# A change to a kernel

A Trainium2 kernel in raw Bass. Each change is traced through the code before it is run; then its result is given, and at the end why.

## The inputs

The reference program's inputs, by name, type and shape:

~~~text
L0_attn_x: float32 [1, 2048, 128]
L0_attn_wq: float32 [128, 128]
L0_attn_w_down: float32 [128, 64]
L0_attn_wk_up: float32 [64, 128]
L0_attn_wv_up: float32 [64, 128]
L0_attn_wo: float32 [128, 128]
L0_ffn_in_proj_w: float32 [384, 128]
L0_ffn_in_proj_b: float32 [384]
L0_ffn_out_proj_w: float32 [128, 128]
L0_ffn_out_proj_b: float32 [128]
L0_ffn_ln1_g: float32 [128]
L0_ffn_ln1_b: float32 [128]
L0_ffn_ln2_g: float32 [128]
L0_ffn_ln2_b: float32 [128]
L0_ffn_wg: float32 [128, 8]
L0_ffn_w1: float32 [8, 128, 512]
L0_ffn_b1: float32 [8, 512]
L0_ffn_w2: float32 [8, 512, 128]
L0_ffn_b2: float32 [8, 128]
~~~

## The kernel

This version passes the check below. Parts that the changes do not touch are left out, as marked.

~~~python
from contextlib import ExitStack
import numpy as np
import concourse.bass as bass
from concourse import mybir
from concourse.alu_op_type import AluOpType as ALU
ACT = mybir.ActivationFunctionType
# ... lines 7 to 12 stand in the diff
T = S // P
G = 4
GT = T // G
GW = GT * P
E = 8
FF = 512
FC = FF // P
CAP = S // E
H = 16
HD = D // H
NG = 4
GH = H // NG
PAGE = 32
# ... lines 26 to 31 stand in the diff
SHIFT_ROW = len(Q_PIECE) * HD
MASK_ROW = P - PAGES
VC = 32
def score_banks():
    banks = []
    for c in range(G):
        for j in range(GT * c):
            banks += [[(h, j, GW * c, GW, 0)] for h in range(GH)]
        j, q = GT * c, GW * c
        banks += [[(h, j, q, 4 * P, 0)] for h in range(GH)]
        banks += [[(h, j + 1, q + P, 3 * P, 0), (h, j + 3, q + 3 * P, P, 3 * P)] for h in range(GH)]
        banks += [[(h, j + 2, q + 2 * P, 2 * P, 0), (h + 1, j + 2, q + 2 * P, 2 * P, 2 * P)]
                  for h in range(0, GH, 2)]
    return banks
BANKS = score_banks()
SETS = 2
NE = SETS * len(BANKS) // 2
NB = SETS * len(BANKS) // 4
EB = 3
# ... lines 51 to 58 left out
def build(nc, a, out):
    with ExitStack() as ctx:
        def sb(name, shape, dt=F32):
            return ctx.enter_context(nc.sbuf_tensor(name, shape, dt))
        def sem(name):
            return ctx.enter_context(nc.semaphore(name))
        ps = ctx.enter_context(nc.psum_tensor("ps", [P, 8, 512], F32))
        ident = sb("ident", [P, P])
# ... lines 67 to 69 left out
        neg_half = sb("neg_half", [P, GT])
# ... lines 71 to 74 left out
        wg = sb("wg", [P, E])
        w12 = sb("w12", [P, E * D])
        b12 = sb("b12", [P, D])
        b12_big = sb("b12_big", [P, T, D])
        wqo = sb("wqo", [P, 2, D])
        wdu = sb("wdu", [64, 3, D])
        wkv = sb("wkv", [P, 2, D])
        wsw = sb("wsw", [P, 2, D])
        x_tm = sb("x_tm", [P, T, D])
        trio = sb("trio", [P, 3 * S])
        xT = trio[:, 0:S]
        sin = trio[:, S:2 * S]
        cos = trio[:, 2 * S:3 * S]
        attn_tm = trio[:, 2 * S:3 * S].rearrange("p (t d) -> p t d", d=D)
        stats = sb("stats", [P, T, 6])
        mv = sb("mv", [P, T, 2])
        var_eps = sb("var_eps", [P, T])
        rstd = sb("rstd", [P, T])
        row_max = sb("row_max", [P, T])
        row_sum = sb("row_sum", [P, T])
        row_pick = sb("row_pick", [P, T])
        gate = sb("gate", [P, T])
        pick_bf = sb("pick_bf", [P, T * E], BF16)
        pick = sb("pick", [P, T, E])
        coefT = sb("coefT", [P, P])
        arena = sb("arena", [P, 14336])
# ... lines 101 to 107 stand in the diff
        expo = arena[:, 13952:14080].rearrange("p (t e) -> p t e", e=E)
        coef = arena[:, 14080:14208].rearrange("p (t e) -> p t e", e=E)
        ranked = arena[:, 14208:14336].rearrange("p (t e) -> p t e", e=E)
# ... lines 111 to 118 stand in the diff
        fold = packed[:].rearrange("p a b h n -> p (a b h n)").bitcast(F32)
        w1T = fold[:, 0:4096].rearrange("p (e c d) -> p e c d", e=E, c=FC)
        w2 = fold[:, 4096:8192].rearrange("p (e c d) -> p e c d", e=E, c=FC)
        b1_only = fold[:, 8192:12288].rearrange("p (c e t f) -> p c e t f", c=FC, e=E, t=T)
        b1_t = fold[:, 12288:12320].rearrange("p (c e) -> p c e", c=FC)
        e_is = fold[:, 12416:13440].rearrange("p (e t f) -> p e t f", e=E, t=T)
        b2_rep = fold[:, 13440:13568]
        wv = fold[:, 13568:13696]
        woT = fold[:, 13696:13824]
        bv = fold[:, 13824:13825]
        bv_rep = fold[:, 13952:14080]
        ob_rep = fold[:, 14080:14208]
        v_tm = sb("v_tm", [P, T, D])
# ... lines 132 to 137 stand in the diff
        shift_dram = nc.dram_tensor("shift_dram", [H, S], F32).ap()
        shift3_dram = nc.dram_tensor("shift3_dram", [3, H, S], BF16).ap()
        x_in = [sem(f"x_in{g}") for g in range(G)]
        w_in = [sem(f"w_in{e}") for e in range(E)]
        packed_in = [sem(f"packed_in{s}") for s in range(SETS)]
        const_in, mha_in, fold_in, att_in, rope_in, template_in = (sem(n) for n in
            ("const_in", "mha_in", "fold_in", "att_in", "rope_in", "template_in"))
        prep_pool, prep_dve, prep_act, prep_mm = (sem(n) for n in ("prep_pool", "prep_dve", "prep_act", "prep_mm"))
        ln_part, ln_stats, ln_var, ln_rstd = (sem(n) for n in ("ln_part", "ln_stats", "ln_var", "ln_rstd"))
        normed, turned, copied = sem("normed"), sem("turned"), sem("copied")
        mha_mm, mha_read, logit_mm = sem("mha_mm"), sem("mha_read"), sem("logit_mm")
# ... lines 149 to 162 stand in the diff
        out_mm, stored = sem("out_mm"), sem("stored")
        block = ctx.enter_context(nc.Block())
        def norm_no(n, k):
            return 4 * n + k
        def turn_no(n, k):
            return 4 * n + k
        def cols(g):
            return slice(GW * g, GW * (g + 1))
        def bank_tiles(b):
# ... lines 172 to 178 stand in the diff
            for g in range(G):
# ... lines 180 to 185 stand in the diff
            for dst, src in ((wv, a["wv"]), (woT, a["woT"]), (bv, a["bv"]), (ob_rep, a["ob"].partition_broadcast(P)),
# ... lines 187 to 194 stand in the diff
            for dst, src in ((wqo[:, 0, :], a["wq"]), (wqo[:, 1, :], a["wo"]), (wdu[:, 0, :], a["w_downT"]),
# ... lines 196 to 237 stand in the diff
                sp.wait_ge(x_new, 2 * G + g + 1)
                sp.dma_start(out[cols(g), :].rearrange("(t p) d -> p t d", p=P),
                             x_tm[:, GT * g:GT * (g + 1), :]).then_inc(stored, 16)
            sp.wait_ge(stored, 16 * G)
        @block.gpsimd
        def _(pool):
            def ln_rsqrt(no, g):
                pool.wait_ge(ln_stats, G * no + g + 1)
                pool.tensor_scalar(var_eps[:, GT * g:GT * (g + 1)], mv[:, GT * g:GT * (g + 1), 1], EPS, None, ALU.add).then_inc(ln_var, 1)
                pool.wait_ge(ln_var, G * no + g + 1)
                pool.tensor_tensor(rstd[:, GT * g:GT * (g + 1)], var_eps[:, GT * g:GT * (g + 1)], neg_half[:],
                                   ALU.pow).then_inc(ln_rstd, 1)
            pool.memset(neg_half[:], -0.5).then_inc(prep_pool, 1)
            pool.wait_ge(prep_pool, 1)
            for g in range(G):
                ln_rsqrt(norm_no(0, 0), g)
# ... lines 254 to 260 stand in the diff
                                   e_is.rearrange("p e t f -> p e (t f)"), ALU.mult).then_inc(prep_pool, 1)
            def feed_forward(n):
                if n:
                    for g in range(G):
                        ln_rsqrt(norm_no(n, 0), g)
                pool.wait_ge(prep_pool, 2)
                for g in range(G):
# ... lines 268 to 270 left out
                    pool.tensor_tensor(xb[:, t, :], x_tm[:, t, :], rows_of(lnb[:, 3, :]), ALU.add).then_inc(xb_ready, 1)
                for g in range(G):
                    ln_rsqrt(norm_no(n, 1), g)
                for g in range(G):
                    t = slice(GT * g, GT * (g + 1))
                    pool.wait_ge(normed, G * (3 * n + 1) + g + 1)
                    pool.tensor_tensor(y1[:, t, :], y[:, t, :], rows_of(lnb[:, 0, :]), ALU.mult).then_inc(y1_ready, 1)
                    pool.wait_ge(y1_ready, 2 * (G * n + g) + 1)
                    pool.tensor_tensor(y1[:, t, :], y1[:, t, :], rows_of(lnb[:, 1, :]), ALU.add).then_inc(y1_ready, 1)
                if n == 0:
                    pool.wait_ge(prep_dve, 4)
                    pool.tensor_tensor(b12_big[:], b12[:].unsqueeze(1).to_broadcast([P, T, D]),
                                       tile_is[:].unsqueeze(2).to_broadcast([P, T, D]), ALU.mult).then_inc(prep_pool, 1)
                for t in range(T):
                    k = T * n + t
                    pool.wait_ge(pair_ready, k + 1)
                    if t >= 2:
                        pool.wait_ge(z_ready, k - 1)
                    q = quad[:, t % 2, :]
                    pool.tensor_tensor(q, pair[:, t % 2, 0:2 * D], pair[:, t % 2, 2 * D:4 * D],
                                       ALU.add).then_inc(quad_ready, 1)
                    pool.wait_ge(quad_ready, 2 * k + 1)
                    pool.tensor_tensor(q[:, 0:D], q[:, 0:D], q[:, D:2 * D], ALU.add).then_inc(quad_ready, 1)
                    pool.wait_ge(quad_ready, 2 * k + 2)
                    if t % GT == 0:
                        pool.wait_ge(bias_read, G * n + t // GT + 1)
                    pool.tensor_tensor(y[:, t, :], q[:, 0:D], y1[:, t, :], ALU.add).then_inc(z_ready, 1)
                    if t >= 5 and t % GT == 1:
                        ln_rsqrt(norm_no(n, 2), t // GT - 1)
                ln_rsqrt(norm_no(n, 2), G - 1)
            feed_forward(0)
# ... lines 302 to 313 stand in the diff
                if g >= SETS:
                    pool.wait_ge(pv_done, PB + (g - SETS + 1) * NB // SETS)
                pool.tensor_copy(v_st[:, g % SETS, :, :, 0:HD],
                                 v_tm[:, :, GH * HD * g:GH * HD * (g + 1)].rearrange("p t (h d) -> p t h d", d=HD)
# ... lines 318 to 320 left out
        def _(act):
            def copy_turned(no, g, bank, dst):
                act.wait_ge(turned, G * no + g + 1)
                nc.scalar.activation(dst[:, cols(g)], ps[:, bank, :], ACT.Copy).then_inc(copied, 1)
            def feed_forward(n):
# ... lines 326 to 329 left out
                for g in range(G):
                    act.wait_ge(turned, G * turn_no(n, 1) + g + 1)
                    nc.scalar.activation(y1T[:, cols(g)], ps[:, 4 + g % 2, :], ACT.Identity,
# ... lines 333 to 335 left out
                if n == 0:
                    for b in range(2):
                        act.wait_ge(prep_mm, 3 + b)
                        nc.scalar.activation(w12[:, 512 * b:512 * (b + 1)], ps[:, b, :], ACT.Copy).then_inc(prep_act, 1)
                act.wait_ge(coef_mm, n + 1)
                nc.scalar.activation(coefT[:], ps[:, 2, 0:P], ACT.Copy).then_inc(coefT_ready, 1)
                for t in range(T):
                    k = T * n + t
                    act.wait_ge(expert_mm, k + 1)
                    act.wait_ge(coef_ready, n + 1)
# ... lines 346 to 352 stand in the diff
            feed_forward(0)
            for g in range(G):
                copy_turned(2, g, 6 + g % 2, xT)
            for w in range(2 * G + 1):
                if w < 2 * G:
# ... lines 358 to 363 stand in the diff
                                         ACT.Copy).then_inc(mid_piece, 1)
            for g in range(G):
                act.wait_ge(v_mm, g + 1)
                nc.scalar.activation(v_tm[:, GT * g:GT * (g + 1), :], bank_tiles(g), ACT.Copy).then_inc(v_ready, 1)
            act.sem_inc(exp_done, EB)
            with act.Fori(0, NG // SETS) as i:
                for n in range(NE):
# ... lines 371 to 373 left out
                    src = ps[:, 2 * (n % EB):2 * (n % EB) + 2, :].rearrange("p b n -> p (b n)")
                    nc.scalar.activation(pexp[:, 2 * (n // 2 % PB) + n % 2, :], src, ACT.Exp,
                                         scale=SCALE).then_inc(exp_done, 1)
# ... lines 377 to 380 left out
        def _(dve):
            def ln_stats_of(no, g, src):
                for t in range(GT * g, GT * (g + 1)):
                    ins = dve.bn_stats(stats[:, t, :], src[:, t, :])
# ... lines 385 to 388 left out
                ins.then_inc(ln_stats, 1)
            def normalise(no, turn, g, src, dst):
                dve.wait_ge(ln_stats, G * no + g + 1)
# ... lines 392 to 397 left out
            def feed_forward(n):
# ... lines 399 to 406 left out
                if n == 0:
                    dve.wait_ge(mha_in, 16 * 7)
                    dve.tensor_copy(bv_rep, bv.to_broadcast([P, D])).then_inc(prep_dve, 1)
                    dve.wait_ge(const_in, 16 * SMALL)
                    dve.wait_ge(prep_mm, 2)
                    dve.tensor_tensor(w_mha[:], ps[:, 7, 0:D], ident[:], ALU.add).then_inc(prep_dve, 1)
                    dve.tensor_tensor(b_mha[:], ps[:, 7, D:2 * D], ob_rep, ALU.add).then_inc(prep_dve, 1)
                    dve.wait_ge(prep_dve, 3)
                for g in range(G):
                    t = slice(GT * g, GT * (g + 1))
                    dve.wait_ge(mha_mm, G * n + g + 1)
                    dve.tensor_tensor(y[:, t, :], bank_tiles(2 + g % 2), rows_of(b_mha[:]), ALU.add).then_inc(mha_read, 1)
# ... lines 419 to 422 left out
                lg = ps[:, 6, 0:T * E].rearrange("p (t e) -> p t e", e=E)
                def over_experts(v):
                    return v.unsqueeze(2).to_broadcast([P, T, E])
                dve.wait_ge(logit_mm, G * n + G)
                dve.tensor_reduce(row_max[:], lg, AX, ALU.max).then_inc(route, 1)
                dve.wait_ge(route, 5 * n + 1)
                dve.tensor_tensor(logit, lg, over_experts(row_max[:]), ALU.subtract).then_inc(logit_sub, 1)
                if n == 0:
                    dve.wait_ge(prep_mm, 5)
                    dve.tensor_tensor(b12[:], ps[:, 3, 0:D], b2_rep, ALU.add).then_inc(prep_dve, 1)
                    dve.wait_ge(prep_mm, 6)
                    dve.tensor_copy(wkv[:].rearrange("p a d -> p (a d)"), ps[:, 4, 0:2 * D]).then_inc(prep_dve, 1)
                dve.wait_ge(exp_ready, n + 1)
                dve.tensor_reduce(row_sum[:], expo, AX, ALU.add).then_inc(route, 1)
                dve.scalar_tensor_tensor(ranked, expo, 1.0, rank[:], ALU.is_ge, ALU.mult).then_inc(route, 1)
                dve.wait_ge(route, 5 * n + 3)
                dve.reciprocal(gate[:], row_sum[:]).then_inc(route, 1)
                dve.tensor_reduce(row_pick[:], ranked, AX, ALU.max).then_inc(route, 1)
                dve.wait_ge(route, 5 * n + 5)
                dve.tensor_tensor(pick_bf[:].rearrange("p (t e) -> p t e", e=E), ranked, over_experts(row_pick[:]),
# ... lines 443 to 445 left out
                dve.wait_ge(pick_ready, 2 * n + 2)
                place = ps[:, 7, 0:T * E].rearrange("p (t e) -> p t e", e=E)
                dve.scalar_tensor_tensor(pick[:], place, float(CAP), pick[:], ALU.is_le, ALU.mult).then_inc(z_part, 1)
# ... lines 449 to 462 stand in the diff
                def finish(g):
                    for t in range(GT * g, GT * (g + 1)):
                        ins = dve.scalar_tensor_tensor(y[:, t, :], y[:, t, :], mv[:, t, 0:1], lnb[:, 2, :],
                                                       ALU.subtract, ALU.mult)
                    ins.then_inc(z_part, 1)
                    dve.wait_ge(z_part, n * (1 + G) + 1 + g + 1)
                    dve.wait_ge(ln_rstd, G * norm_no(n, 2) + g + 1)
                    dve.wait_ge(xb_ready, G * n + g + 1)
                    for t in range(GT * g, GT * (g + 1)):
                        ins = dve.scalar_tensor_tensor(x_tm[:, t, :], y[:, t, :], rstd[:, t:t + 1], xb[:, t, :],
                                                       ALU.mult, ALU.add)
                    ins.then_inc(x_new, 1)
                for t in range(T):
                    k, g = T * n + t, t // GT
                    if t % GT == 0:
                        dve.wait_ge(bias_mm, G * n + g + 1)
                        dve.wait_ge(y1_ready, 2 * (G * n + g) + 2)
# ... lines 480 to 498 stand in the diff
            feed_forward(0)
            for g in range(G):
                dve.wait_ge(x_new, g + 1)
                ln_stats_of(norm_no(0, 3), g, x_tm)
            for g in range(G):
                normalise(norm_no(0, 3), 2, g, x_tm, xn)
            dve.wait_ge(att_in, 16 * 5)
            for k, w in enumerate((wqo[:, 0, :], wkv[:, 0, :])):
                even_odd = w.rearrange("p (n two) -> p n two", two=2)
# ... lines 508 to 514 stand in the diff
                    dve.wait_ge(proj_mm, w + 1)
                    if w >= 2:
                        dve.wait_ge(rotated, w - 1)
                    for k, table in enumerate((cos, sin)):
                        dve.tensor_tensor(rope[:, w % 2, k, :], ps[:, 4 * (g % 2) + 2 * side + k, :],
                                          table[:, cols(g)], ALU.mult).then_inc(rope_part, 1)
                if 1 <= w <= 2 * G:
# ... lines 522 to 525 left out
                    dve.tensor_tensor(rope[:, v % 2, 3, :], rope[:, v % 2, 2, :], piece[:, v % 2, 0, cols(v // 2)],
                                      ALU.subtract).then_inc(rest_ready, 1)
                if w >= 2:
                    v = w - 2
# ... lines 530 to 554 stand in the diff
                    for c in range(G):
                        no = i * (SETS * G) + (s * G + c)
                        b = c % OB
                        dve.wait_ge(pv_done, i * NB + (PB + s * (NB // SETS) + CHUNK_END[c] + 1))
                        dve.tensor_copy(o_sb[:, b, :], ps[:, 6 + b, :]).then_inc(o_copied, 1)
                        dve.wait_ge(o_turned, no + 1)
                        turned_o = ps[:, 6 + b, :].rearrange("p (t h v) -> p t h v", h=GH, v=VC)
                        dve.reciprocal(den[:, b, :, :], turned_o[:, :, :, HD]).then_inc(den_ready, 1)
                        dve.wait_ge(den_ready, no + 1)
                        dst = attn_tm[:, GT * c:GT * (c + 1), bass.ds(i * (SETS * GH * HD) + s * GH * HD, GH * HD)]
                        dve.tensor_tensor(dst.rearrange("p t (h d) -> p t h d", d=HD), turned_o[:, :, :, 0:HD],
                                          den[:, b, :, :].unsqueeze(3).to_broadcast([P, GT, GH, HD]),
                                          ALU.mult).then_inc(o_read, 1)
            for g in range(G):
                t = slice(GT * g, GT * (g + 1))
                dve.wait_ge(out_mm, g + 1)
                dve.tensor_tensor(x_tm[:, t, :], x_tm[:, t, :], bank_tiles(2 + g % 2), ALU.add).then_inc(x_new, 1)
            feed_forward(1)
        @block.tensor
        def _(pe):
            def turn(no, g, bank, src, free=None):
# ... lines 576 to 586 left out
            def feed_forward(n):
                if n == 0:
                    pe.wait_ge(const_in, 16 * SMALL)
                for g in range(G + 1):
                    if g < G:
                        turn(turn_no(n, 0), g, g % 2, xn)
                    if g == 0 and n == 0:
                        pe.wait_ge(mha_in, 16 * 7)
                        pe.matmul(ps[:, 7, 0:D], wv, woT, start=True, stop=True).then_inc(prep_mm, 1)
                        pe.wait_ge(prep_dve, 1)
                        pe.matmul(ps[:, 7, D:2 * D], bv_rep, woT, start=True, stop=True).then_inc(prep_mm, 1)
# ... lines 598 to 612 left out
                if n == 0:
                    pe.wait_ge(mha_read, G)
                    pe.wait_ge(prep_pool, 2 + FC)
# ... lines 616 to 628 left out
                    for k in range(2):
                        ins = pe.matmul(ps[:, 4, D * k:D * (k + 1)], wdu[:, 0, :], wdu[:, 1 + k, :], start=True, stop=True)
# ... lines 631 to 634 left out
                pe.matmul(ps[:, 7, 0:T * E], tri_bf[:, 0, :], pick_bf[:], start=True, stop=False)
                for back in range(1, T):
                    ins = pe.matmul(ps[:, 7, E * back:T * E], tri_bf[:, 1, :], pick_bf[:, 0:E * (T - back)],
# ... lines 638 to 640 left out
                pe.transpose(ps[:, 2, 0:P], coef.rearrange("p t e -> p (t e)"), ident[:]).then_inc(coef_mm, 1)
                pe.wait_ge(coefT_ready, n + 1)
                if n == 0:
                    pe.wait_ge(prep_pool, 3 + FC)
                    pe.wait_ge(prep_act, 2)
                    pe.wait_ge(prep_dve, 5)
                for t in range(T):
                    k, g = T * n + t, t // GT
                    if t % GT == 0:
                        if g >= 2:
                            pe.wait_ge(bias_read, G * n + g - 1)
                        for j in range(GT):
                            ins = pe.matmul(ps[:, 6 + g % 2, D * j:D * (j + 1)], coefT[:], b12_big[:, t + j, :],
# ... lines 654 to 660 stand in the diff
                                        w12[:, 512 * b:512 * (b + 1)], start=True, stop=True)
                    ins.then_inc(expert_mm, 1)
            feed_forward(0)
            for g in range(G):
                turn(2, g, 6 + g % 2, xn)
            pe.wait_ge(prep_dve, 9)
            for w in range(2 * G):
                g, side = w // 2, w % 2
                pe.wait_ge(copied, G * 2 + (g + 1 if g == 0 else G))
                if g >= 2:
                    pe.wait_ge(rope_part, 2 * (w - 4) + 2)
                for k, lhs in enumerate(((wqo[:, 0, :], wsw[:, 0, :]), (wkv[:, 0, :], wsw[:, 1, :]))[side]):
                    ins = pe.matmul(ps[:, 4 * (g % 2) + 2 * side + k, :], lhs, xT[:, cols(g)], start=True, stop=True)
                ins.then_inc(proj_mm, 1)
# ... lines 675 to 697 stand in the diff
                    s, first = n // (NE // SETS), 2 * (n % (NE // SETS))
                    if first == 0:
                        pe.wait_ge(packed_in[s], i * (16 * (PACK_DMAS + 1)) + 16 * (PACK_DMAS + 1))
                    pe.wait_ge(exp_done, i * NE + (EB + previous_exp(n) + 1))
                    for b in range(2):
                        for h, j, q, w, col in BANKS[first + b]:
                            ins = pe.matmul(ps[:, 2 * (n % EB) + b, col:col + w], packed[:, s, 1, h, P * j:P * (j + 1)],
                                            packed[:, s, 0, h, q:q + w], start=True, stop=True)
                    ins.then_inc(score_mm, 1)
                def values(m):
                    s, first = m // (NB // SETS), 4 * (m % (NB // SETS))
                    if first == 0:
                        pe.wait_ge(v_staged, i * SETS + s + 2)
                    pe.wait_ge(exp_done, i * NE + (EB + 2 * m + 2))
                    for b in range(4):
                        for h, j, q, w, col in BANKS[first + b]:
                            c = chunk_of((h, j, q, w, col))
                            if j == 0 and h == 0:
                                pe.wait_ge(o_read, i * (SETS * G) + (s * G + c + 1))
                            last = j == GT * c + 2
                            ins = pe.matmul(ps[32 * h:32 * h + VC, 6 + c % OB, q - GW * c:q - GW * c + w],
# ... lines 719 to 721 left out
                def turn_output(k):
                    pe.wait_ge(o_copied, i * (SETS * G) + k + 1)
# ... lines 724 to 736 left out
            pe.wait_ge(o_read, OB + NG * G)
            for g in range(G + 1):
                if g < G:
                    if g >= 2:
                        pe.wait_ge(copied, G * 3 + g - 1)
                    for k in range(GT):
                        ins = pe.transpose(ps[:, g % 2, P * k:P * (k + 1)], attn_tm[:, GT * g + k, :], ident[:])
# ... lines 744 to 751 left out
CHUNK_END = [max(n for n, bank in enumerate(BANKS) if chunk_of(bank[0]) == c) // 4 for c in range(G)]
def bf16_bits(x):
    return (x.astype(np.float32).view(np.uint32) >> 16).astype(np.uint16)
def constants():
# ... lines 756 to 762 stand in the diff
    k_side = np.zeros((P - SHIFT_ROW, S))
    k_side[0:3] = 1
    rel = MASK_ROW - SHIFT_ROW
    q_side[rel:] = np.arange(PAGES)[:, None] > page[None, :]
    k_side[rel:] = np.where(np.arange(PAGES)[:, None] == page[None, :], MASKED, 0.0)
    return {
        "ident": np.eye(P, dtype=np.float32),
        "tri": bf16_bits(np.stack([np.triu(np.ones((P, P))), np.ones((P, P))], axis=1)),
        "tile_is": (te[:, None] // E == np.arange(T)[None, :]).astype(np.float32),
# ... lines 772 to 777 stand in the diff
def kernel(**inputs):
    import concourse.bacc as _bacc
    from concourse.bass_utils import run_bass_kernel_spmd as _run
    v = {k: np.asarray(x) for k, x in inputs.items()}
    arrays = {
        "x": v["L0_attn_x"].reshape(S, D),
        "wv": v["L0_ffn_in_proj_w"][2 * D:3 * D], "bv": v["L0_ffn_in_proj_b"][2 * D:3 * D].reshape(D, 1),
        "woT": v["L0_ffn_out_proj_w"].T, "ob": v["L0_ffn_out_proj_b"],
# ... lines 786 to 792 stand in the diff
    arrays.update(constants())
    arrays = {k: np.ascontiguousarray(x) for k, x in arrays.items()}
    nc = _bacc.Bacc("TRN2", target_bir_lowering=False, num_devices=1)
    a = {k: nc.dram_tensor(f"in_{k}", x.shape, mybir.dt.from_np(x.dtype), kind="ExternalInput").ap()
         for k, x in arrays.items()}
    out = nc.dram_tensor("out_rows", (S, D), F32, kind="ExternalOutput").ap()
    build(nc, a, out)
    r = _run(nc, [{f"in_{k}": x for k, x in arrays.items()}], core_ids=[0])
    return r.results[0]["out_rows"].reshape(1, S, D)
~~~

## The check

Each version is built for the chip and then run in the instruction-level simulator with its race detector on. The run must end, and the outputs must be finite and agree with the reference within bounds. A version can fail by a data race, a semaphore race, a deadlock, NaN or inf, wrong values, a read of memory that it has not written, or a refusal by the build. The simulator fills memory that was never written with NaN and refuses most reads of bytes that still belong to an earlier tile.

## Change 1, to the kernel above

~~~diff
--- before.py
+++ after.py
@@ -7,6 +7,7 @@
 AX = mybir.AxisListType.X
 F32 = mybir.dt.float32
 BF16 = mybir.dt.bfloat16
+I32 = mybir.dt.int32
 P = 128
 D = 128
 S = 2048
@@ -26,6 +27,7 @@
 PAGES = S // PAGE
 EPS = 1e-5
 SCALE = float(HD) ** -0.5
+SAFE = 40.0
 MASKED = -1e30
 Q_PIECE = (0, 0, 0, 1, 1, 2)
 K_PIECE = (0, 1, 2, 0, 1, 0)
@@ -101,7 +103,7 @@
         def rows(k):
             return arena[:, S * k:S * (k + 1)].rearrange("p (t d) -> p t d", d=D)
         xn, y, y1, xb, y1T = rows(0), rows(1), rows(2), rows(3), arena[:, 4 * S:5 * S]
-        prod = arena[:, 10240:12288].rearrange("p (b n) -> p b n", b=2)
+        prod = arena[:, 10240:11264].rearrange("p (b n) -> p b n", b=2)
         pair = arena[:, 12288:13312].rearrange("p (b n) -> p b n", b=2)
         quad = arena[:, 13312:13824].rearrange("p (b n) -> p b n", b=2)
         logit = arena[:, 13824:13952].rearrange("p (t e) -> p t e", e=E)
@@ -111,8 +113,9 @@
         piece = arena[:, 0:6144].bitcast(BF16).rearrange("p (s k n) -> p s k n", s=2, k=3)
         pexp = arena[:, 6144:14336].rearrange("p (b n) -> p b n", b=2 * PB)
         rope = arena[:, 6144:10240].rearrange("p (b k n) -> p b k n", b=2, k=4)
-        shift = arena[0:H, 10240:12288]
-        shift_rest = arena[0:H, 12288:14336]
+        square = arena[:, 10240:12288].bitcast(BF16).rearrange("p (w n) -> p w n", w=2 * G)
+        shift = arena[0:H, 9216:11264]
+        shift_rest = arena[0:H, 11264:13312]
         shift3 = arena[0:H, 6144:9216].bitcast(BF16).rearrange("h (k n) -> h k n", k=3)
         oT = arena[:, 12288:14336]
         packed = sb("packed", [P, SETS, 2, GH, S], BF16)
@@ -132,6 +135,13 @@
         v_st = sb("v_st", [P, SETS, T, GH, VC])
         o_sb = sb("o_sb", [P, 2, GW])
         den = sb("den", [P, 2, GT, GH])
+        head_of = sb("head_of", [P, H], BF16)
+        half = sb("half", [H, 2])
+        longest = sb("longest", [H, 2])
+        ratio = sb("ratio", [H, 4])
+        line = sb("line", [H, 2])
+        beyond = sb("beyond", [H, 2])
+        flag = sb("flag", [1, 1], I32)
         top = sb("top", [P, P])
         topT = sb("topT", [GH * T, P])
         piece_dram = nc.dram_tensor("piece_dram", [2, 3, H, HD, S], BF16).ap()
@@ -149,14 +159,16 @@
         route, logit_sub, exp_ready, pick_ready, place_mm, coef_ready, coef_mm, coefT_ready = (sem(n) for n in
             ("route", "logit_sub", "exp_ready", "pick_ready", "place_mm", "coef_ready", "coef_mm", "coefT_ready"))
         y1_ready, xb_ready, bias_mm, bias_read = (sem(n) for n in ("y1_ready", "xb_ready", "bias_mm", "bias_read"))
-        expert_mm, low_ready, high_ready, pair_ready, quad_ready, z_ready = (sem(n) for n in
-            ("expert_mm", "low_ready", "high_ready", "pair_ready", "quad_ready", "z_ready"))
+        expert_mm, high_ready, pair_ready, quad_ready, z_ready = (sem(n) for n in
+            ("expert_mm", "high_ready", "pair_ready", "quad_ready", "z_ready"))
         z_part, x_new = sem("z_part"), sem("x_new")
         proj_mm, rope_part, rotated, high_piece, rest_ready, mid_piece, low_piece = (sem(n) for n in
             ("proj_mm", "rope_part", "rotated", "high_piece", "rest_ready", "mid_piece", "low_piece"))
         v_mm, v_ready, v_staged, piece_out = (sem(n) for n in ("v_mm", "v_ready", "v_staged", "piece_out"))
         max_in, max_mm, max_read, top_mm, top_ready, top_out = (sem(n) for n in
             ("max_in", "max_mm", "max_read", "top_mm", "top_ready", "top_out"))
+        squared, norm_mm, bound, root_ready, beyond_mm, flag_ready, true_shift = (sem(n) for n in
+            ("squared", "norm_mm", "bound", "root_ready", "beyond_mm", "flag_ready", "true_shift"))
         shift_in, shift_ready, shift_out = (sem(n) for n in ("shift_in", "shift_ready", "shift_out"))
         score_mm, exp_done, pv_done = sem("score_mm"), sem("exp_done"), sem("pv_done")
         o_copied, o_turned, den_ready, o_read = (sem(n) for n in ("o_copied", "o_turned", "den_ready", "o_read"))
@@ -172,7 +184,7 @@
             return ps[:, b, :].rearrange("p (t d) -> p t d", d=D)
         def rows_of(v, n=GT):
             return v.unsqueeze(1).to_broadcast([P, n, D])
-        SMALL = 5
+        SMALL = 6
         PACK_DMAS = len(Q_PIECE) + len(K_PIECE)
         @block.sync
         def _(sp):
@@ -180,6 +192,7 @@
                 sp.dma_start(x_tm[:, GT * g:GT * (g + 1), :],
                              a["x"][cols(g), :].rearrange("(t p) d -> p t d", p=P)).then_inc(x_in[g], 16)
             for dst, src in ((ident[:], a["ident"]), (tri_bf[:], a["tri"].bitcast(BF16)), (tile_is[:], a["tile_is"]),
+                             (head_of[:], a["head_of"].bitcast(BF16)),
                              (rank[:], a["rank"].partition_broadcast(P)),
                              (fold[:, 12416:13440], a["e_is"].partition_broadcast(P))):
                 sp.dma_start(dst, src).then_inc(const_in, 16)
@@ -187,8 +200,7 @@
                              (g1c[:], a["g1c"]), (lnb[:], a["lnb"].partition_broadcast(P)), (wg[:], a["wg"])):
                 sp.dma_start(dst, src).then_inc(mha_in, 16)
             sp.dma_start(b1_t, a["b1_t"]).then_inc(fold_in, 16)
-            for t in range(T):
-                sp.dma_start(b2_rep[E * t:E * (t + 1), :], a["b2"]).then_inc(fold_in, 16)
+            sp.dma_start(b2_rep, a["b2_rep"]).then_inc(fold_in, 16)
             for e in range(E):
                 sp.dma_start(w1T[:, e, :, :], a["w1T"][e].rearrange("(p c) d -> p c d", c=FC)).then_inc(w_in[e], 16)
                 sp.dma_start(w2[:, e, :, :], a["w2"][e].rearrange("(p c) d -> p c d", c=FC)).then_inc(w_in[e], 16)
@@ -196,42 +208,50 @@
                              (wdu[:, 1, :], a["wk_up"]), (wdu[:, 2, :], a["wv_up"])):
                 sp.dma_start(dst, src).then_inc(att_in, 16)
             for i, dst in enumerate((cos, sin)):
-                for h in range(H):
-                    sp.dma_start(dst[HD * h:HD * (h + 1), :], a["rope"][i]).then_inc(rope_in, 16)
+                sp.dma_start(dst, a["rope"][i]).then_inc(rope_in, 16)
             sp.wait_ge(prep_mm, PREP_MM)
             sp.wait_ge(prep_dve, PREP_DVE)
             for s in range(SETS):
                 for side in range(2):
-                    for h in range(GH):
-                        sp.dma_start(packed[SHIFT_ROW:P, s, side, h, :], a["template"][side].bitcast(BF16)).then_inc(template_in, 16)
+                    src = a["template"][side].bitcast(BF16).unsqueeze(1).to_broadcast([P - SHIFT_ROW, GH, S])
+                    sp.dma_start(packed[SHIFT_ROW:P, s, side, :, :], src).then_inc(template_in, 16)
             for g in range(G):
                 for side in range(2):
                     sp.wait_ge(low_piece, 2 * g + side + 1)
                     dst = piece_dram[side, :, :, :, cols(g)].rearrange("k h d n -> (h d) k n")
                     sp.dma_start(dst, piece[:, side, :, cols(g)]).then_inc(piece_out, 16)
             sp.wait_ge(piece_out, 16 * 2 * G)
-            sp.wait_ge(template_in, 16 * SETS * 2 * GH)
+            sp.wait_ge(template_in, 16 * SETS * 2)
             def load_packed(s, first_head, done):
                 for side, pieces in enumerate((Q_PIECE, K_PIECE)):
                     for b, k in enumerate(pieces):
                         src = piece_dram[side, k, bass.ds(first_head, GH), :, :].rearrange("h d n -> d h n")
                         sp.dma_start(packed[HD * b:HD * (b + 1), s, side, :, :], src).then_inc(done, 16)
-            sp.sem_inc(top_out, 16)
-            with sp.Fori(0, NG) as g:
-                sp.wait_ge(top_mm, g + 1)
-                load_packed(0, g * GH, max_in)
-                sp.wait_ge(top_ready, g + 2)
-                dst = shift_dram[bass.ds(g * GH, GH), :].rearrange("h (t p) -> (h t) p", p=P)
-                sp.dma_start(dst, topT[:, :]).then_inc(top_out, 16)
-            sp.wait_ge(top_out, 16 + 16 * NG)
-            sp.dma_start(shift, shift_dram[:, :]).then_inc(shift_in, 16)
-            sp.wait_ge(shift_ready, 4)
+            for g in range(SETS):
+                load_packed(g, g * GH, packed_in[g])
+            sp.wait_ge(flag_ready, 1)
+            beyond_safe = sp.value_load(flag[0:1, 0:1], min_val=0, max_val=H)
+            with sp.If(beyond_safe > 0):
+                sp.wait_ge(packed_in[0], 16 * PACK_DMAS)
+                sp.sem_inc(top_out, 16)
+                with sp.Fori(0, NG) as g:
+                    sp.wait_ge(top_mm, g + 1)
+                    load_packed(0, g * GH, max_in)
+                    sp.wait_ge(top_ready, g + 2)
+                    dst = shift_dram[bass.ds(g * GH, GH), :].rearrange("h (t p) -> (h t) p", p=P)
+                    sp.dma_start(dst, topT[:, :]).then_inc(top_out, 16)
+                sp.wait_ge(top_out, 16 + 16 * NG)
+                sp.dma_start(shift, shift_dram[:, :]).then_inc(shift_in, 16)
+                sp.wait_ge(top_mm, 1 + NG)
+                load_packed(0, 0, max_in)
+                sp.wait_ge(max_in, 16 * PACK_DMAS * (NG + 1))
+            sp.wait_ge(shift_ready, 1)
             sp.dma_start(shift3_dram.rearrange("k h n -> h k n"), shift3).then_inc(shift_out, 16)
             sp.wait_ge(shift_out, 16)
             for g in range(NG):
                 if g >= SETS:
                     sp.wait_ge(score_mm, (g - SETS + 1) * NE // SETS)
-                load_packed(g % SETS, g * GH, packed_in[g % SETS])
+                    load_packed(g % SETS, g * GH, packed_in[g % SETS])
                 sp.dma_start(packed[SHIFT_ROW:SHIFT_ROW + 3, g % SETS, 0, :, :],
                              shift3_dram[:, GH * g:GH * (g + 1), :]).then_inc(packed_in[g % SETS], 16)
             for g in range(G):
@@ -254,7 +274,7 @@
             pool.wait_ge(mha_in, 16 * 7)
             pool.tensor_scalar(lnb[:, 2:4, :], lnb[:, 2:4, :], 0.5, None, ALU.mult).then_inc(prep_pool, 1)
             pool.wait_ge(const_in, 16 * SMALL)
-            pool.wait_ge(fold_in, 16 * (1 + T))
+            pool.wait_ge(fold_in, 16 * 2)
             for c in range(FC):
                 pool.tensor_tensor(b1_only[:, c, :, :, :].rearrange("p e t f -> p e (t f)"),
                                    b1_t[:, c, :].unsqueeze(2).to_broadcast([P, E, T * E]),
@@ -302,12 +322,18 @@
             for g in range(G):
                 ln_rsqrt(norm_no(0, 3), g)
             pool.memset(v_st[:], 1.0).then_inc(v_staged, 1)
+            pool.memset(half[:, 0:1], 0.5).then_inc(root_ready, 1)
+            pool.memset(half[:, 1:2], -0.5).then_inc(root_ready, 1)
             for w in range(2 * G):
                 pool.wait_ge(rope_part, 2 * w + 2)
                 if w >= 2:
                     pool.wait_ge(rest_ready, w - 1)
+                    pool.wait_ge(squared, w - 1)
                 pool.tensor_tensor(rope[:, w % 2, 2, :], rope[:, w % 2, 0, :], rope[:, w % 2, 1, :],
                                    ALU.add).then_inc(rotated, 1)
+            pool.wait_ge(root_ready, 2)
+            pool.wait_ge(bound, 6)
+            pool.tensor_tensor(ratio[:, 2:4], ratio[:, 1:2].to_broadcast([H, 2]), half[:], ALU.pow).then_inc(root_ready, 1)
             pool.wait_ge(v_ready, G)
             pool.wait_ge(v_staged, 1)
             for g in range(NG):
@@ -346,7 +372,7 @@
                     if t >= 2:
                         act.wait_ge(pair_ready, k - 1)
                     for e in range(E // 2, E):
-                        ins = nc.scalar.activation(prod[:, t % 2, D * e:D * (e + 1)],
+                        ins = nc.scalar.activation(prod[:, t % 2, D * (e - E // 2):D * (e - E // 2 + 1)],
                                                    ps[:, 2 * (t % 3) + 1, D * (e - E // 2):D * (e - E // 2 + 1)],
                                                    ACT.Copy, scale=coef[:, t, e:e + 1])
                     ins.then_inc(high_ready, 1)
@@ -358,6 +384,7 @@
                     act.wait_ge(rotated, w + 1)
                     nc.scalar.activation(piece[:, w % 2, 0, cols(w // 2)], rope[:, w % 2, 2, :],
                                          ACT.Copy).then_inc(high_piece, 1)
+                    nc.scalar.activation(square[:, w, :], rope[:, w % 2, 2, :], ACT.Square).then_inc(squared, 1)
                 if w >= 1:
                     act.wait_ge(rest_ready, w)
                     nc.scalar.activation(piece[:, (w - 1) % 2, 1, cols((w - 1) // 2)], rope[:, (w - 1) % 2, 3, :],
@@ -449,14 +476,6 @@
                 dve.wait_ge(z_part, 1 + n * (1 + G))
                 dve.tensor_tensor(coef, pick[:], over_experts(gate[:]), ALU.mult).then_inc(coef_ready, 1)
                 dve.wait_ge(coef_ready, n + 1)
-                def sum_pair(t):
-                    k = T * n + t
-                    dve.wait_ge(high_ready, k + 1)
-                    dve.wait_ge(low_ready, k + 1)
-                    if t >= 2:
-                        dve.wait_ge(quad_ready, 2 * (k - 2) + 1)
-                    dve.tensor_tensor(pair[:, t % 2, :], prod[:, t % 2, 0:4 * D], prod[:, t % 2, 4 * D:8 * D],
-                                      ALU.add).then_inc(pair_ready, 1)
                 def stats_z(g):
                     dve.wait_ge(z_ready, T * n + GT * (g + 1))
                     ln_stats_of(norm_no(n, 2), g, y)
@@ -480,19 +499,18 @@
                         tt = slice(t, t + GT)
                         dve.tensor_tensor(y1[:, tt, :], y1[:, tt, :], bank_tiles(6 + g % 2), ALU.add).then_inc(bias_read, 1)
                     dve.wait_ge(expert_mm, k + 1)
+                    dve.wait_ge(high_ready, k + 1)
                     if t >= 2:
-                        dve.wait_ge(pair_ready, k - 1)
-                    dve.tensor_tensor(prod[:, t % 2, 0:4 * D].rearrange("p (e d) -> p e d", d=D),
-                                      ps[:, 2 * (t % 3), :].rearrange("p (e d) -> p e d", d=D),
-                                      coef[:, t, 0:E // 2].unsqueeze(2).to_broadcast([P, E // 2, D]),
-                                      ALU.mult).then_inc(low_ready, 1)
-                    if t >= 1:
-                        sum_pair(t - 1)
+                        dve.wait_ge(quad_ready, 2 * (k - 2) + 1)
+                    for e in range(E // 2):
+                        ins = dve.scalar_tensor_tensor(pair[:, t % 2, D * e:D * (e + 1)],
+                                                       ps[:, 2 * (t % 3), D * e:D * (e + 1)], coef[:, t, e:e + 1],
+                                                       prod[:, t % 2, D * e:D * (e + 1)], ALU.mult, ALU.add)
+                    ins.then_inc(pair_ready, 1)
                     if t >= 5 and t % GT == 1:
                         stats_z(g - 1)
                     if t >= 7 and t % GT == 3:
                         finish(g - 1)
-                sum_pair(T - 1)
                 stats_z(G - 1)
                 dve.wait_ge(ln_stats, G * norm_no(n, 2) + G)
                 finish(G - 1)
@@ -508,7 +526,7 @@
                 to = wsw[:, k, :].rearrange("p (n two) -> p n two", two=2)
                 dve.tensor_scalar(to[:, :, 0], even_odd[:, :, 1], -1.0, None, ALU.mult).then_inc(prep_dve, 1)
                 dve.tensor_copy(to[:, :, 1], even_odd[:, :, 0]).then_inc(prep_dve, 1)
-            dve.wait_ge(rope_in, 16 * 2 * H)
+            dve.wait_ge(rope_in, 16 * 2)
             for w in range(2 * G + 2):
                 if w < 2 * G:
                     g, side = w // 2, w % 2
@@ -530,25 +548,52 @@
                     dve.wait_ge(mid_piece, v + 1)
                     dve.tensor_tensor(piece[:, v % 2, 2, cols(v // 2)], rope[:, v % 2, 3, :],
                                       piece[:, v % 2, 1, cols(v // 2)], ALU.subtract).then_inc(low_piece, 1)
-            dve.memset(top[:, GH * T:P], 0.0).then_inc(max_read, 2)
-            dve.sem_inc(top_ready, 1)
-            with dve.Fori(0, NG) as gg:
-                for m in range(GH * T):
-                    t = m % T
-                    dve.wait_ge(max_mm, gg * (GH * T) + m + 1)
-                    flat = ps[:, 4 * (m % 2):4 * (m % 2) + 4, :].rearrange("p b n -> p (b n)")
-                    dve.tensor_reduce(top[:, m:m + 1], flat[:, 0:P * (t + 1)], AX, ALU.max).then_inc(max_read, 1)
-                dve.wait_ge(top_mm, gg + 2)
-                dve.wait_ge(top_out, gg * 16 + 16)
-                dve.tensor_scalar(topT[:], ps[0:GH * T, 0, 0:P], -1.0, None, ALU.mult).then_inc(top_ready, 1)
-            dve.wait_ge(shift_in, 16)
-            dve.tensor_copy(shift3[:, 0, :], shift).then_inc(shift_ready, 1)
-            dve.wait_ge(shift_ready, 1)
-            dve.tensor_tensor(shift_rest, shift, shift3[:, 0, :], ALU.subtract).then_inc(shift_ready, 1)
-            dve.wait_ge(shift_ready, 2)
-            dve.tensor_copy(shift3[:, 1, :], shift_rest).then_inc(shift_ready, 1)
-            dve.wait_ge(shift_ready, 3)
-            dve.tensor_tensor(shift3[:, 2, :], shift_rest, shift3[:, 1, :], ALU.subtract).then_inc(shift_ready, 1)
+            norms = [ps[0:H, 4 * b:4 * b + 4, :].rearrange("h b n -> h (b n)") for b in (1, 0)]
+            for side in range(2):
+                dve.wait_ge(norm_mm, side + 1)
+                dve.tensor_reduce(longest[:, side:side + 1], norms[side], AX, ALU.max).then_inc(bound, 1)
+            dve.wait_ge(bound, 2)
+            dve.tensor_scalar(longest[:], longest[:], 1e-12, None, ALU.max).then_inc(bound, 1)
+            dve.wait_ge(bound, 3)
+            dve.reciprocal(ratio[:, 0:1], longest[:, 0:1]).then_inc(bound, 1)
+            dve.tensor_tensor(beyond[:, 0:1], longest[:, 0:1], longest[:, 1:2], ALU.mult).then_inc(bound, 1)
+            dve.wait_ge(bound, 5)
+            dve.tensor_tensor(ratio[:, 1:2], ratio[:, 0:1], longest[:, 1:2], ALU.mult).then_inc(bound, 1)
+            dve.tensor_scalar(beyond[:, 1:2], beyond[:, 0:1], (SAFE / SCALE) ** 2, None, ALU.is_le).then_inc(bound, 1)
+            dve.memset(shift3[:, 1:3, :], 0.0).then_inc(bound, 1)
+            dve.wait_ge(root_ready, 3)
+            dve.tensor_scalar(line[:, 0:1], ratio[:, 2:3], -0.51, None, ALU.mult).then_inc(bound, 1)
+            dve.tensor_scalar(line[:, 1:2], longest[:, 1:2], ratio[:, 3:4], -0.51, ALU.mult, ALU.mult).then_inc(bound, 1)
+            dve.wait_ge(bound, 10)
+            dve.tensor_scalar(shift3[:, 0, :], norms[0], line[:, 0:1], line[:, 1:2], ALU.mult, ALU.add).then_inc(bound, 1)
+            dve.tensor_scalar(beyond[:, 1:2], beyond[:, 1:2], -1.0, 1.0, ALU.mult, ALU.add).then_inc(bound, 1)
+            dve.wait_ge(bound, 11)
+            dve.wait_ge(beyond_mm, 1)
+            dve.tensor_scalar(flag[:], ps[0:1, 0, 0:1], -2.0, None, ALU.mult).then_inc(flag_ready, 1)
+            dve.wait_ge(flag_ready, 1)
+            beyond_safe = dve.value_load(flag[0:1, 0:1], min_val=0, max_val=H)
+            with dve.If(beyond_safe > 0):
+                dve.memset(top[:, GH * T:P], 0.0).then_inc(max_read, 2)
+                dve.sem_inc(top_ready, 1)
+                with dve.Fori(0, NG) as gg:
+                    for m in range(GH * T):
+                        t = m % T
+                        dve.wait_ge(max_mm, gg * (GH * T) + m + 1)
+                        flat = ps[:, 4 * (m % 2):4 * (m % 2) + 4, :].rearrange("p b n -> p (b n)")
+                        dve.tensor_reduce(top[:, m:m + 1], flat[:, 0:P * (t + 1)], AX, ALU.max).then_inc(max_read, 1)
+                    dve.wait_ge(top_mm, gg + 2)
+                    dve.wait_ge(top_out, gg * 16 + 16)
+                    dve.tensor_scalar(topT[:], ps[0:GH * T, 0, 0:P], -1.0, None, ALU.mult).then_inc(top_ready, 1)
+                dve.wait_ge(shift_in, 16)
+                dve.tensor_copy(shift3[:, 0, :], shift).then_inc(true_shift, 1)
+                dve.wait_ge(true_shift, 1)
+                dve.tensor_tensor(shift_rest, shift, shift3[:, 0, :], ALU.subtract).then_inc(true_shift, 1)
+                dve.wait_ge(true_shift, 2)
+                dve.tensor_copy(shift3[:, 1, :], shift_rest).then_inc(true_shift, 1)
+                dve.wait_ge(true_shift, 3)
+                dve.tensor_tensor(shift3[:, 2, :], shift_rest, shift3[:, 1, :], ALU.subtract).then_inc(true_shift, 1)
+                dve.wait_ge(true_shift, 4)
+            dve.sem_inc(shift_ready, 1)
             dve.sem_inc(o_read, OB)
             with dve.Fori(0, NG // SETS) as i:
                 for s in range(SETS):
@@ -654,7 +699,7 @@
                                             start=True, stop=True)
                         ins.then_inc(bias_mm, 1)
                     if t >= 3:
-                        pe.wait_ge(low_ready, k - 2)
+                        pe.wait_ge(pair_ready, k - 2)
                         pe.wait_ge(high_ready, k - 2)
                     for b in range(2):
                         ins = pe.matmul(ps[:, 2 * (t % 3) + b, :], y1T[:, P * t:P * (t + 1)],
@@ -675,23 +720,35 @@
             pe.wait_ge(rope_part, 2 * 6)
             for g in range(G):
                 by_tile(g, g, xT, wkv[:, 1, :], v_mm)
-            pe.wait_ge(v_ready, G)
+            pe.wait_ge(squared, 2 * G)
             pe.wait_ge(rope_part, 2 * 2 * G)
-            pe.sem_inc(top_mm, 1)
-            with pe.Fori(0, NG) as gg:
-                pe.wait_ge(max_in, gg * (16 * PACK_DMAS) + 16 * PACK_DMAS)
-                pe.wait_ge(top_ready, gg + 1)
-                for m in range(GH * T):
-                    h, t = m // T, m % T
-                    pe.wait_ge(max_read, gg * (GH * T) + m + 1)
-                    for n in range(0, P * (t + 1), 512):
-                        w = min(512, P * (t + 1) - n)
-                        ins = pe.matmul(ps[:, 4 * (m % 2) + n // 512, 0:w], packed[:, 0, 0, h, P * t:P * (t + 1)],
-                                        packed[:, 0, 1, h, n:n + w], start=True, stop=True)
-                    ins.then_inc(max_mm, 1)
-                pe.wait_ge(max_read, gg * (GH * T) + GH * T + 2)
-                pe.transpose(ps[:, 0, 0:P], top[:], ident[:]).then_inc(top_mm, 1)
-            pe.wait_ge(top_ready, 1 + NG)
+            for side in range(2):
+                if side:
+                    pe.wait_ge(v_ready, G)
+                for g in range(G):
+                    ins = pe.matmul(ps[0:H, 4 * (1 - side) + g, :], head_of[:], square[:, 2 * g + side, :],
+                                    start=True, stop=True)
+                ins.then_inc(norm_mm, 1)
+            pe.wait_ge(bound, 12)
+            pe.matmul(ps[0:1, 0, 0:1], beyond[:, 1:2], neg_half[0:H, 0:1], start=True, stop=True).then_inc(beyond_mm, 1)
+            pe.wait_ge(flag_ready, 1)
+            beyond_safe = pe.value_load(flag[0:1, 0:1], min_val=0, max_val=H)
+            with pe.If(beyond_safe > 0):
+                pe.sem_inc(top_mm, 1)
+                with pe.Fori(0, NG) as gg:
+                    pe.wait_ge(max_in, gg * (16 * PACK_DMAS) + 16 * PACK_DMAS)
+                    pe.wait_ge(top_ready, gg + 1)
+                    for m in range(GH * T):
+                        h, t = m // T, m % T
+                        pe.wait_ge(max_read, gg * (GH * T) + m + 1)
+                        for n in range(0, P * (t + 1), 512):
+                            w = min(512, P * (t + 1) - n)
+                            ins = pe.matmul(ps[:, 4 * (m % 2) + n // 512, 0:w], packed[:, 0, 0, h, P * t:P * (t + 1)],
+                                            packed[:, 0, 1, h, n:n + w], start=True, stop=True)
+                        ins.then_inc(max_mm, 1)
+                    pe.wait_ge(max_read, gg * (GH * T) + GH * T + 2)
+                    pe.transpose(ps[:, 0, 0:P], top[:], ident[:]).then_inc(top_mm, 1)
+                pe.wait_ge(top_ready, 1 + NG)
             pe.sem_inc(pv_done, PB)
             with pe.Fori(0, NG // SETS) as i:
                 def scores(n):
@@ -756,7 +813,7 @@
     inv = 1.0 / 10000.0 ** (np.arange(0, HD, 2, dtype=np.float32) / HD)
     ang = np.outer(np.arange(S, dtype=np.float32), inv)
     rope = np.stack([np.cos(ang), np.sin(ang)]).astype(np.float32)
-    rope = np.ascontiguousarray(np.repeat(rope.transpose(0, 2, 1), 2, axis=1))
+    rope = np.tile(np.repeat(rope.transpose(0, 2, 1), 2, axis=1), (1, H, 1))
     te = np.arange(P)
     page = np.arange(S) // PAGE
     q_side = np.zeros((P - SHIFT_ROW, S))
@@ -772,6 +829,7 @@
         "rank": np.tile(E - np.arange(E, dtype=np.float32), T),
         "e_is": np.ascontiguousarray(np.broadcast_to((np.arange(E)[:, None, None] == np.arange(E)[None, None, :]),
                                                      (E, T, E)).astype(np.float32)).reshape(-1),
+        "head_of": bf16_bits(te[:, None] // HD == np.arange(H)[None, :]),
         "rope": rope,
         "template": bf16_bits(np.stack([q_side, k_side])),
     }
@@ -786,7 +844,7 @@
         "g1c": np.stack([v["L0_ffn_ln1_g"], v["L0_ffn_ln1_b"]], axis=1),
         "lnb": np.stack([v["L0_ffn_ln1_g"], v["L0_ffn_ln1_b"], v["L0_ffn_ln2_g"], v["L0_ffn_ln2_b"]]),
         "wg": v["L0_ffn_wg"], "w1T": v["L0_ffn_w1"].transpose(0, 2, 1), "w2": v["L0_ffn_w2"],
-        "b1_t": v["L0_ffn_b1"].reshape(E, P, FC).transpose(1, 2, 0), "b2": v["L0_ffn_b2"],
+        "b1_t": v["L0_ffn_b1"].reshape(E, P, FC).transpose(1, 2, 0), "b2_rep": np.tile(v["L0_ffn_b2"], (T, 1)),
         "wq": v["L0_attn_wq"], "wo": v["L0_attn_wo"], "w_downT": v["L0_attn_w_down"].T,
         "wk_up": v["L0_attn_wk_up"], "wv_up": v["L0_attn_wv_up"],
     }
~~~

### Trace

1. Hunks, in order.
 - `I32`, `SAFE`: constants.
 - `prod` shrinks to 2 x 512. `square` takes arena 10240:12288. `shift` moves to 9216:11264 and `shift_rest` to 11264:13312.
 - New small tiles `head_of`, `half`, `longest`, `ratio`, `line`, `beyond`, `flag`.
 - `low_ready` goes; `squared`, `norm_mm`, `bound`, `root_ready`, `beyond_mm`, `flag_ready`, `true_shift` come.
 - SP: `SMALL` 6; single DMAs for `b2_rep` and `rope`; broadcast over the heads for the templates; packed sets 0 and 1 loaded early; `If` around the exact maximum.
 - Pool: `fold_in` 32, `half` memsets, `squared` wait, `pow`.
 - ACT: high experts go to `prod` columns 0..511; a Square per w.
 - DVE: fused pair; norm bound; flag; `If`.
 - PE: `pair_ready` wait; norm matmuls into banks 0..7; count matmul in bank 0; `If`.
 - Host: tiled `rope`, `head_of`, `b2_rep`.

2. DMA counts. `const_in` now gets ident, tri, tile_is, head_of, rank and e_is: 6 x 16, equal to `16 * SMALL`. `fold_in` gets b1_t and b2_rep: 32, matching `16 * 2`. `rope_in` gets 2 DMAs, and DVE waits for 32. `template_in` gets SETS x 2 = 4 DMAs, and the wait is 64. Shapes: rope is [2, 8, S] tiled by H=16 to [2, 128, S]. `b2_rep` is [8, 128] tiled by 16 to [128, 128], row E*t+e as before. The template source is [80, 4, 2048] against `packed[48:128, s, side, :, :]`, the same shape. Does DVE read `b2_rep` without a wait? It waits `prep_mm` 5; PE passes `prep_pool` 2+FC before those products, and Pool waited `fold_in` 32 earlier.

3. Space. Large tiles: packed 65536, arena 57344, trio 24576, v_st 16384, x_tm, b12_big and v_tm 24576 together: 188416. Adding w12 4096, o_sb 4096, wqo/wkv/wsw 3072, wdu 1536, b12 512, ident 512, top/topT 1024, coefT 512, pick 512, pick_bf 256, stats 384, mv 128, den 128, six row tiles 384, wg 32, neg_half 16 gives 205616. The names on the hidden lines appear to be tri_bf 512, tile_is 64, rank 512, g1c 8, lnb 2048, w_mha 512, b_mha 512: about 209784, though their declarations are left out. New tiles are 32+8+8+16+8+8+4 = 84 bytes, 224 if each takes 32. That is about 210008, under the about 208 KiB given in the Trainium skill's "SBUF — State Buffer".

4. Fused pair. At t=0, ACT writes high experts into `prod[:, 0, 0:512]`; DVE waits `high_ready, k + 1` and `expert_mm, k + 1`. It computes ps[low] * coef + prod for e=0..3, pairing e with e+4 as the old addition did. There is one PSUM input, one SBUF input and an fp32 [P,1] scalar, which is legal. At t=2 DVE waits `quad_ready` 1, Pool's read of pair slot 0. At t=15 it waits 2*13+1=27, the first quad op of t=13. ACT at t=2 waits `pair_ready` 1, the read of prod slot 0. PE at t=3 waits `pair_ready` 1 and `high_ready` 1 for banks 0 and 1. ACT uses the odd bank and DVE the even one, so they do not collide.

5. Could removing `sum_pair` make a cycle? At t=5 DVE posts pair 6, then `stats_z(0)` needs z_ready 4, which needs pair 4 and bias_read 1. At t=7 `finish(0)` needs Pool's rsqrt after z of t=5; pair 6 exists. At the end all 16 pairs exist before `stats_z(3)`. Nothing loops.

6. Square. w writes 512 bf16 in 10240:12288, outside rope 6144:10240. Earlier readers of prod there finished before x_new, which leads to `rotated`. Pool rewrites `rope[w%2, 2]` at w=2 after `squared` 1, at w=7 after `squared` 6: exactly w-2 done.

7. Norm matmuls. Operands are bf16 [128,16] and [128,512]; output is 16 x 512 in one bank. Side 0 uses banks 4..7 and `norms[0]` is b=1, banks 4..7; side 1 uses 0..3 and `norms[1]` agrees. Are the banks free? `rope_part` 16 covers all projections, and side 1 waits `v_ready, G`, ACT's read of banks 0..3. DVE reads 4..7 while PE writes 0..3.

8. `bound` by hand: reduces 1, 2; max 3; reciprocal 4; product 5; ratio 6; is_le 7; memset 8; line 9, 10; shift3 11; one-minus 12. Pool's wait for 6 covers `ratio[:, 1:2]`. Both `line` operations wait `root_ready` 3, and the two half memsets plus pow give 3. `line` is read after 10. PE waits 12 and reads `beyond[:, 1:2]` with `neg_half`; result -0.5 x count, times -2.0 gives the count 0..16 in int32. DVE's last read of banks 4..7 is at 11; bank 0 was last read at 2. Each same-engine read-after-write here has a wait; the Trainium skill's "VectorE: DVE Perf Modes" warns that the DRAIN does not make one safe.

9. Cycle among engines here? Pool waits `bound` 6 before v staging. That needs norm_mm 2, then ACT's v_ready, which needs PE's v_mm and no Pool step after `rotated`. No cycle. DVE waits beyond_mm after issuing 12.

10. shift3 occupies 6144:9216, over rope. Is rope still read by another engine? norm_mm follows `squared` 8, and DVE's low pieces waited `mid_piece` 8; Pool's additions precede `rotated` 8. The bytes are free. It does not touch `square`.

11. `dve.sem_inc(shift_ready, 1)` stands alone. The Trainium skill's "PSUM — Partial Sum Buffer" warns that such an increment does not signal completion of the instruction before it. Here `dve.wait_ge(bound, 11)` precedes it on the safe path, covering memset 8 and shift3 11; the taken path has `true_shift` 4.

12. Packed. Sets 0 and 1 get 12 DMAs early and 1 shift DMA later: 208 = 16 x 13, PE's wait at i=0. For g=2, 3 the load is now inside `if g >= SETS` after score_mm, and with the shift DMA it adds 208. Early loads fill rows 0:48, templates 48:128; rows 48:51 are rewritten after template_in 64. Fold bytes are guarded by `prep_mm` and `prep_dve` waits already passed.

13. Branch. All three engines wait `flag_ready` 1, then load one value, so they agree. Taken: SP waits set 0's prefetch, reloads it NG times plus once, and waits 16*12*5. `top_mm` 1 permits g=0; PE waits max_in 192. `shift` overlaps square, whose readers are finished. No wait is stranded when it is not taken.

14. Values. With Q², K² the largest squared norms, shift = -0.51(|q|²K/Q + KQ), at most -1.02|q|K by the mean inequality. This covers bf16 squaring error. Below SAFE, exponents stay above roughly -82, normal in fp32, and the common shift cancels in the division. Rounding shift to bf16 is harmless, and the other two pieces are zeroed.

15. Weighing. No fault was found. The riskiest access is shift3 written over rope and sent by SP, closed by `dve.wait_ge(bound, 11)` before `sem_inc(shift_ready, 1)`. What remains open is builder behaviour of `value_load` on PE, on which the Trainium skill does not say. The forecast is a pass.

Verdict before the run: it passes the check (chance of passing: 85 in 100).

### Result

The version failed with a data race.

~~~text
RaceCondition: Single-core race (core 0)
READ(mv) without proper synchronization with prior op WRITE(mv) which is DVE instruction #146, but this READ is only synchronized with DVE instructions through #145.
Prior Instruction I-2025 : DVE BNStatsAggregate wait:S[ln_part]>=9 out=[dt.float32@mv_set:[[32, 128], [1, 2]]] in=[dt.float32@stats_set:[[96, 128], [1, 6]]] 
Current Instruction I-2043 : DVE TensorScalarPtr out=[dt.float32@arena_set+2048:[[14336, 128], [1, 128]]] in=[dt.float32@arena_set+2048:[[14336, 128], [1, 128]], dt.float32@mv_set:[[32, 128], [1, 1]], dt.float32@lnb_set+256:[[512, 128], [1, 128]]] op0=AluOpType.subtract reverse0=False op1=AluOpType.mult reverse1=False apply_transpose=False is_tensor_scalar_addr=False is_scalar_tensor_tensor=True is_tensor_tensor_scan=False negate_second_output=False 
~~~

## Trying a fix

The message says that DVE's `TensorScalarPtr`, the first operation of `finish`, reads `mv` while ordered only after DVE instruction #145; the `BNStatsAggregate` that writes `mv` is #146. At t=5 `stats_z(0)` issues it, and at t=7 `finish(0)` reads `mv[:, t, 0:1]` before its `ln_rstd` wait. Formerly `sum_pair(6)` at t=7 waited for `low_ready` 7, posted by DVE after `stats_z(0)`. The change deletes that wait. Its replacement, `quad_ready` 11, rests on pair 6, posted before `stats_z(0)`. A repair must make DVE wait for `ln_stats` before each `finish` inside the loop: 8n+... is avoided by using `G * norm_no(n, 2) + g`, which is 9 at t=7. The call `finish(G - 1)` already has such a wait, so only the loop's call needs it.

~~~diff
--- before.py
+++ after.py
@@ -511,4 +511,5 @@
                         stats_z(g - 1)
                     if t >= 7 and t % GT == 3:
+                        dve.wait_ge(ln_stats, G * norm_no(n, 2) + g)
                         finish(g - 1)
                 stats_z(G - 1)
~~~

`ln_stats` is posted by the last aggregate of the group, so the count 9 at t=7 covers #146, and 10 and 11 cover the next groups; n=1 follows the same formula. DVE posts these counts itself at t=5, 9 and 13, before the waits, so no cycle arises. No tile or semaphore is added. The remaining risk is a later fault hidden so far, in the norm bound or in the three branches on `flag`. Chance of passing: 80 in 100.

The patched version passed the check.

The pass confirms that the added wait closes the race; the patched version was not run on a chip. It cures the fault by a real completion wait and gives up no part of the change.

- "8n+..." is an unfinished formula: `G * norm_no(n, 2) + g` is 16n + 8 + g.
- "must" is too strong: `dve.wait_ge(pair_ready, k)` there would also do.
- "posted by the last aggregate" rests partly on left-out lines.

## Why change 1 failed

The deciding rule is in the message: a read must be synchronised with the earlier write, on one engine too. The passing kernel had a second cover: at t=7 `dve.wait_ge(pair_ready, k - 1)` was met by `sum_pair(5)`, issued at t=6.

"VectorE: DVE Perf Modes" reports stale [P,1] scalars between consecutive operations, cured by one intervening operation. Eight pair operations intervene here, so harm on a chip is unlikely; not run.

The trace in hindsight. Steps 4 and 5 went wrong. Step 4 listed the waits of the fused pair for PSUM banks and slots. Step 5 asked only whether removing `sum_pair` could "make a cycle" and ended "Nothing loops." It said "At t=7 `finish(0)` needs Pool's rsqrt after z of t=5; pair 6 exists", without noticing that the first loop of `finish` stands before `dve.wait_ge(ln_rstd, ...)`.

It was assumed that the deleted waits on `low_ready` and `pair_ready` protected only `prod`. They were DVE waits on DVE increments, so they also covered everything that DVE had issued before those increments.

The printed code showed the gap: `dve.wait_ge(ln_stats, G * norm_no(n, 2) + G)` stood only before the last `finish(G - 1)`, and no wait on `ln_stats` preceded `finish(g - 1)` in the loop until the patched version. Step 8 applied the same-engine read-after-write rule to the `bound` chain only.

To carry over. When a change removes waits, an engine's waits on its own increments included, list every earlier write and read which those waits also covered, and find the wait, chain of waits or explicit drain that now stands between each write and the next read or write of those bytes, and between each read and their next write.
